# A change to a kernel

A Trainium2 kernel in raw Bass for eight cores. Each change is traced through the code before it is run; then its result is given, and at the end why.

## The inputs

From the reference program:

~~~python
kernel_name = 'mk_seq_preln_d1_jaxref_2048_523892'
def setup_inputs(seed: int = 0):
    np.random.seed(seed)
    _w = jnp.asarray
    def _L0_attn_setup():
        import jax, jax.numpy as jnp
        import numpy as np
        DIM = 2048
        N_HEAD = 16
        HEAD_DIM = DIM // N_HEAD
        key = jax.random.key(seed)
        k1, k2, k3 = jax.random.split(key, 3)
        B, N = (8, 4096)
        x = jax.random.normal(k1, (B, N, DIM), dtype=jnp.float32)
        w_qkv = jax.random.normal(k2, (3 * DIM, DIM), dtype=jnp.float32) * DIM ** (-0.5)
        w_proj = jax.random.normal(k3, (DIM, DIM), dtype=jnp.float32) * DIM ** (-0.5)
        return {'x': x, 'w_qkv': w_qkv, 'w_proj': w_proj}
    _L0_attn_in = _L0_attn_setup()
    def _L0_ffn_setup():
        import jax, jax.numpy as jnp
        import numpy as np
        LHS_BITS = 8
        RHS_BITS = 8
        def fake_quant(x, bits, axes):
            qmax = 2.0 ** (bits - 1) - 1.0
            amax = jnp.max(jnp.abs(x), axis=axes, keepdims=True)
            scale = jnp.where(amax > 0, amax / qmax, jnp.ones_like(amax))
            q = jnp.clip(jnp.round(x / scale), -qmax, qmax) * scale
            return x + jax.lax.stop_gradient(q - x)
        key = jax.random.key(seed)
        k1, k2, k3 = jax.random.split(key, 3)
        B, S, D, F = (4, 2048, 2048, 2048)
        x = jax.random.normal(k1, (B, S, D), dtype=jnp.float32)
        kernel = jax.random.normal(k2, (D, F), dtype=jnp.float32) * (1.0 / np.sqrt(D))
        bias = jax.random.normal(k3, (F,), dtype=jnp.float32) * 0.02
        return {'x': x, 'kernel': kernel, 'bias': bias}
    _L0_ffn_in = _L0_ffn_setup()
    _d = {
        "L0_attn_x": _L0_attn_in["x"],
        "L0_attn_w_qkv": _L0_attn_in["w_qkv"],
        "L0_attn_w_proj": _L0_attn_in["w_proj"],
        "L0_ffn_kernel": _L0_ffn_in["kernel"],
        "L0_ffn_bias": _L0_ffn_in["bias"],
    }
    _x0 = _d["L0_attn_x"]
    _d["L0_attn_x"] = jax.random.normal(jax.random.fold_in(jax.random.key(seed), 1), (1, 8192, 2048), dtype=_x0.dtype)
    del _x0
    return _d
~~~

## The kernel

This version passes the check below. Parts that the changes do not touch are left out, as marked.

~~~python
import numpy as np
import ml_dtypes
import concourse.bass as bass
import concourse.mybir as mybir
from concourse.bass_utils import run_bass_kernel_spmd
BF = ml_dtypes.bfloat16
F32 = mybir.dt.float32
BF16 = mybir.dt.bfloat16
F16 = mybir.dt.float16
I16 = mybir.dt.int16
I8 = mybir.dt.int8
AF = mybir.ActivationFunctionType
ALU = mybir.AluOpType
AX = mybir.AxisListType
NL, D, H, HD, E = 1024, 2048, 16, 128, 6144
NT, NC, NE, NG = 8, 16, 48, 32
SCALE = float(HD) ** -0.5
EPS = 1e-5
GUARD = 1e-30
Q = 1.0 / 127.0
MAGIC = 12582912.0
NW, NX = 6, 4
HEADE, SE0, NP = 4, 6, 18
TAILE = NE - SE0 - 2 * NP
VT = 6
JOBS = ([(e, 0) for e in range(HEADE)] + [(e, 1) for e in range(HEADE)]
        + [(e, h) for e in range(HEADE, SE0) for h in range(2)]
        + [(e, 0) for e in range(NE - TAILE, NE)]
        + [(e, 1) for e in range(NE - TAILE, NE)])
NJ = len(JOBS)
JIDX = {jb: j for j, jb in enumerate(JOBS)}
NH = 2 * SE0
NQ = NJ - TAILE
P0 = TAILE
Y0 = P0 + 32
NS = Y0 + 32
YORD = ([(k, u) for u in range(4) for k in range(2)]
        + [(k, u) for k in range(2, NT) for u in range(4)])
YIDX = {ku: y for y, ku in enumerate(YORD)}
L0, LP = P0 + 5, 6
LASTF = ((0, 2), (2, 3), (3, 4))
LASTC = ((1536, 1792), (1792, 2048), (0, 512), (512, 1024), (1024, 1536))
SLOTB = (0, 1, 5)
def _qbank(j):
    if j >= NQ:
        return SLOTB[(j - NQ) % 3]
    if j >= NH:
        return (j - NH) % 3
    return {8: 5, 9: 1, 10: 3, 11: 2}.get(j, j % 5)
QBANK = [_qbank(j) for j in range(NJ)]
QPREV = [max([i for i in range(j) if QBANK[i] == QBANK[j]], default=None)
         for j in range(NJ)]
def wslot(e):
    if e < NW:
        return e
    if e < NW + NX:
        return e
    return (e - NW - NX) % NW
def wcount(e):
    return 16 * (1 + sum(wslot(i) == wslot(e) for i in range(e)))
PSTEPS = [(0, 0), (5, 1), (9, 2), (15, 3), (19, 4)]
PANEL = {(29 * i + a) // 4: (i, k) for i in range(NC // 2) for a, k in PSTEPS}
SETS = ((0, 1, 2), (4, 3, 5))
ORDER = (1, 5, 6, 2, 7, 3, 4)
def prod(p, m):
    return 7 * p + ORDER.index(m) + 1
def build_program():
    nc = bass.Bass("TRN2", target_bir_lowering=False,
                   dynamic_dma_scratch_size=8192)
    d_xatt = nc.dram_tensor("x_att", [NL, D], F32, kind="ExternalInput").ap()
    d_xres = nc.dram_tensor("x_res", [NL, D], F32, kind="ExternalInput").ap()
    d_wqkv = nc.dram_tensor("wqkv", [128 * NE, D], F32, kind="ExternalInput").ap()
    d_wp = nc.dram_tensor("wp", [512, 8192], F32, kind="ExternalInput").ap()
    d_wk = nc.dram_tensor("wk", [D, D], F32, kind="ExternalInput").ap()
    d_bias = nc.dram_tensor("bias", [1, D], F32, kind="ExternalInput").ap()
    d_ident = nc.dram_tensor("ident", [128, 128], F16, kind="ExternalInput").ap()
    d_idb = nc.dram_tensor("idb", [128, 128], BF16, kind="ExternalInput").ap()
    d_neg = nc.dram_tensor("neg", [128, 128], BF16, kind="ExternalInput").ap()
    d_out = nc.dram_tensor("out", [NL, D], F32, kind="ExternalOutput").ap()
    d_kq = nc.dram_tensor("kq_spill", [512, 8192], I8).ap()
    d_ks = nc.dram_tensor("ks_spill", [1, D], F32).ap()
    d_bq = nc.dram_tensor("bq_spill", [1, D], F32).ap()
    BASE = 8448
    def A(name, shape, dt, offset):
        return nc.alloc_sbuf_tensor_at(name, shape, dt, offset=BASE + offset)
# ... lines 86 to 91 left out
    wqb = [A(f"wqb{i}", [128, 2048], BF16,
             offset=180224 + 4096 * i if i < NW else 98304 + 4096 * (i - NW))
           for i in range(NW + NX)]
    tA = {m: A(f"tA{m}", [128, 4096], F16, offset=o)
          for m, o in ((1, 131072), (2, 139264), (4, 147456))}
    wS = [A(f"wS{m}", [128, 1024], BF16, offset=155648 + 2048 * m)
          for m in range(4)]
    part2 = A("part2", [128, 512], F32, offset=208896)
# ... lines 100 to 139 left out
    def cc(i, n=1):
        return cols[:, i:i + n]
    C_BN = [0, 24]
    C_BN2 = [48, 72]
    C_MV = [96 + 2 * t for t in range(8)]
    C_RS = [112 + t for t in range(8)]
    C_NB = [120 + t for t in range(8)]
    C_KA, C_KS, C_KR = 128, 129, 130
    C_NM = [164, 168]
    C_DEN = [180, 184]
    C_RD = [188, 192]
    C_MV2 = [196 + 2 * t for t in range(8)]
    C_NMU = [212 + t for t in range(8)]
    C_RS2 = [220 + t for t in range(8)]
    C_AM = [228 + t for t in range(8)]
    C_SC = [287 + t for t in range(8)]
    C_RR = [244 + t for t in range(8)]
    C_SX = [252 + t for t in range(8)]
    C_YM = [260, 262]
    C_SY = [268 + t for t in range(8)]
    C_RY = [276 + t for t in range(8)]
    C_EPS = 284
    C_NHALF = 285
    pF = [nc.alloc_psum_tensor(f"pF{i}", [128, 512], F32) for i in range(6)]
    pH = [nc.alloc_psum_tensor(f"pH{i}", [128, 1024], F16) for i in range(2)]
# ... lines 165 to 168 left out
    def S_(name):
        if name not in sems:
            sems[name] = nc.semaphore(name).__enter__()
            cnt[name] = 0
        return sems[name]
    def inc(instr, name, k=1):
        h = S_(name)
        instr.then_inc(h, k)
        cnt[name] += k
        return (name, cnt[name])
    def wt(eng, handle):
        eng.wait_ge(S_(handle[0]), handle[1])
    def xr_half(b, h):
        c0 = 8192 * h + 1024 * b
        return xr[:, c0:c0 + 1024]
    def xr_quarter(b, u):
        c0 = 8192 * (u // 2) + 1024 * b + 512 * (u % 2)
        return xr[:, c0:c0 + 512]
    def xr_cols(b, c0, c1):
        o = 8192 * (c0 // 1024) + 1024 * b + c0 % 1024
        return xr[:, o:o + c1 - c0]
    def xr_tile(b):
        return xr.rearrange("p (h b c) -> p b h c", h=2, b=8)[:, b, :, :]
    def y_int(k):
        return yI[:, 2048 * k:2048 * (k + 1)]
    def halves(tile):
        return tile.rearrange("p (h c) -> p h c", h=2)
    def qkv_dst(e, h):
        T = (qT, kT, vT)[e // 16]
        return T.rearrange("p (x i t) -> p i x t", x=512, i=16, t=2)[
            :, e % 16, 256 * h:256 * h + 256, :]
    def qkv_src(j):
        return pF[QBANK[j]][:, :].rearrange("p (x t) -> p x t", x=256, t=2)
    def at_dst(t, hb):
        n0 = 128 * (t % 4)
        return aT.rearrange("p (h c n) -> p h c n", h=2, c=NC)[
            :, t // 4, 8 * hb:8 * hb + 8, n0:n0 + 128]
    def piece_dst(t, i):
        n0 = 128 * (t % 4) + 32 * i
        return aT.rearrange("p (h c n) -> p h c n", h=2, c=NC)[:, 1, :, n0:n0 + 32]
    def piece_cols(t):
        c0 = 96 + 32 * (t - VT)
        m2 = hst[:, c0:c0 + 8].rearrange("p (i k) -> p i k", i=4)
        return c0, m2, hst[:, c0 + 8:c0 + 12], hst[:, c0 + 12:c0 + 16]
    def pair_cols(p):
        return SE0 + 2 * p, SE0 + 2 * p + 1
    def pair_scale(p):
        return SCALE if SE0 + 2 * p < 16 else 1.0
    def bank_src(i):
        return pF[i][:, :].rearrange("p (x t) -> p x t", x=256, t=2)
    def part_src(p):
        return part[p % 2].rearrange("p (x t) -> p x t", x=256, t=2)
    def w_half(p, i, h):
        return wqb[wslot(pair_cols(p)[i])][:, 1024 * h:1024 * (h + 1)]
    def wait_pair_loaded(eng, p):
        for e in pair_cols(p):
            eng.wait_ge(S_(f"wL{wslot(e)}"), wcount(e))
    def wait_job_evac(eng, j):
        if j % 2 == 0:
            eng.wait_ge(S_("qEvV"), j // 2 + 1)
        else:
            eng.wait_ge(S_("qEvS"), j // 2 + 1)
    with nc.Block() as blk:
# ... lines 232 to 258 left out
                    kqr[ft % 2][:, :]), f"kSp{ft % 2}", 16)
                if ft % 2 == 1:
                    inc(sync.dma_start(d_ks[:, 128 * (ft - 1):128 * (ft + 1)],
                                       kRow[0:1, 0:256]), "kRs", 16)
            inc(sync.dma_start(neg[:, :], d_neg[:, :]), "cN", 16)
            def out_store(k):
                sync.wait_ge(S_("yR"), k + 1)
                if k == NT - 2:
                    sync.wait_ge(S_("yRg"), 1)
                inc(sync.dma_start(
                    d_out[128 * k:128 * (k + 1), :].rearrange(
                        "p (h c) -> p h c", h=2), xr_tile(k)), "oS", 16)
            sync.wait_ge(S_("tO"), NG)
            sync.wait_ge(S_("bSt"), 16)
            inc(sync.dma_start(bqb[:, :], d_bq.partition_broadcast(128)),
                "bqL", 16)
            sync.wait_ge(S_("kRs"), 8 * NC)
            inc(sync.dma_start(ksb[:, :], d_ks.partition_broadcast(128)),
                "ksL", 16)
            for k in range(NT - 1):
                out_store(k)
            k = NT - 1
            for i, (c0, c1) in enumerate(LASTC):
                sync.wait_ge(S_("yRq"), i + 1)
                inc(sync.dma_start(
                    d_out[128 * k:128 * (k + 1), c0:c1],
                    xr_cols(k, c0, c1)), "oS", 16)
            sync.wait_ge(S_("oS"), 16 * (NT + 4))
        @blk.gpsimd
        def _(g):
            def wq_load(e):
                inc(g.dma_start(wqb[wslot(e)][:, :],
                                d_wqkv[128 * e:128 * (e + 1), :]),
                    f"wL{wslot(e)}", 16)
            def wp_load(u, i):
                inc(g.dma_start(wpq[u][:, 2048 * i:2048 * (i + 1)],
                                d_wp[128 * u:128 * (u + 1),
                                     2048 * i:2048 * (i + 1)]),
                    f"wpL{u}", 16)
            def rstd(t):
                g.wait_ge(S_("aVar"), t + 1)
                h = inc(g.tensor_tensor(cc(C_RS[t]), cc(C_MV[t] + 1), cc(C_NHALF),
                                        ALU.pow), "aRs")
                if t < 4:
                    wt(g, h)
                    g.wait_ge(S_("aMu"), t + 1)
                    inc(g.tensor_tensor(cc(C_NB[t]), cc(C_NB[t]), cc(C_RS[t]),
                                        ALU.mult), "aRs")
            def rstd4(t):
                g.wait_ge(S_("aVar"), t + 1)
                _, m2, rs, nb = piece_cols(t)
                h = inc(g.tensor_tensor(rs, m2[:, :, 1],
                                        cc(C_NHALF).broadcast_to([128, 4]),
                                        ALU.pow), "aRs4")
                wt(g, h)
                inc(g.tensor_tensor(nb, m2[:, :, 0], rs, ALU.mult), "aRs4")
            def kq_load(u):
                if u == 0:
                    g.wait_ge(S_("kSp0"), 128)
                    g.wait_ge(S_("kSp1"), 128)
                    g.wait_ge(S_("qMM"), NJ)
                else:
                    g.wait_ge(S_("pMM"), 28 + u)
                inc(g.dma_start(kq[u][:, :], d_kq[128 * u:128 * (u + 1), :],
                                max_dma_last_dim=2048), f"kqL{u}", 16)
            g.wait_ge(S_("vNh"), 1)
            rstd(0)
            for e in range(NW):
                if e < 5:
                    g.wait_ge(S_(f"xL{e + 1}"), 16)
                wq_load(e)
                if e < 5:
                    rstd(e + 1)
                if e == 5:
                    rstd4(6)
                    rstd4(7)
            for e in range(NW, NW + NX):
                wq_load(e)
            for e in range(2):
                g.wait_ge(S_("qMM"), JIDX[(e, 1)] + 1)
                wq_load(e + NW + NX)
            for e in range(2, NW):
                g.wait_ge(S_("qMM"), JIDX[(e, 1)] + 1)
                wq_load(e + NW + NX)
            for p in range(2, NP):
                e = NW + NX + NW + 2 * (p - 2)
                if e < NE:
                    g.wait_ge(S_("sMM"), prod(p, 4))
                    wq_load(e)
                    wq_load(e + 1)
            g.wait_ge(S_("sMM"), prod(NP - 1, 5))
            wp_load(0, 0)
            wp_load(0, 1)
            g.wait_ge(S_("sMM"), prod(NP - 1, 6))
            wp_load(0, 2)
            wp_load(0, 3)
            g.wait_ge(S_("sMM"), prod(NP - 1, 4))
            for i in range(4):
                wp_load(1, i)
            g.wait_ge(S_("kQ"), NC - 1)
            wp_load(2, 0)
            wp_load(2, 1)
            g.wait_ge(S_("kQ"), NC)
            wp_load(2, 2)
            wp_load(2, 3)
            def norm(n):
                g.wait_ge(S_("vRc"), n + 1)
                e3 = Ebuf[n % 2].rearrange("p (j n) -> p j n", j=4)
                rb = cc(C_RD[n % 2], 4).unsqueeze(2).broadcast_to([128, 4, 128])
                inc(g.tensor_tensor(e3, e3, rb, ALU.mult), "gNm")
            for n in range(NG):
                norm(n)
                if n < 4:
                    g.wait_ge(S_("qMM"), JIDX[(NE - TAILE + n, 1)] + 1)
                    wp_load(3, n)
                if n == 16:
                    kq_load(0)
            for u in range(1, 4):
                kq_load(u)
            g.wait_ge(S_("bqL"), 16)
            for y in range(4 * (NT - 1)):
                k, u = YORD[y]
                cs = slice(512 * u, 512 * (u + 1))
                g.wait_ge(S_("yEv"), y + 1)
                inc(g.tensor_tensor(tt[k % 3][:, cs], tt[k % 3][:, cs], bqb[:, cs],
                                    ALU.add), "yB")
            k = NT - 2
            g.wait_ge(S_("yZ"), k + 1)
            h1 = xr_half(k, 1)
            h = inc(g.tensor_scalar(tt[k % 3][:, 1024:2048], y_int(k)[:, 1024:2048],
                                    cc(C_SY[k]), None, ALU.mult), "gS")
            wt(g, h)
            inc(g.tensor_tensor(h1, h1, tt[k % 3][:, 1024:2048], ALU.add), "yRg")
        @blk.scalar
        def _(s):
            def norm(t):
                s.wait_ge(S_("aRs"), 2 * t + 2)
                inc(s.activation(abuf[t % 4][:, :], xbuf[t][:, :], AF.Identity,
                                 bias=cc(C_NB[t]), scale=cc(C_RS[t])), "aN")
            def norm4(t):
                s.wait_ge(S_("aRs4"), 2 * (t - VT) + 2)
                s.wait_ge(S_("aT"), 2 * (t - 3))
                _, _, rs, nb = piece_cols(t)
                for i in range(4):
                    cs = slice(512 * i, 512 * (i + 1))
                    inc(s.activation(abuf[t % 4][:, cs], xbuf[t][:, cs], AF.Identity,
                                     bias=nb[:, i:i + 1], scale=rs[:, i:i + 1]), "aN4")
            def at_evac(t):
                s.wait_ge(S_("aT"), 2 * t + 2)
                src = pH[1][:, :].rearrange("p (c n) -> p c n", c=8)
                inc(s.copy(at_dst(t, 1), src), "aEvS")
            def q_evac(j):
                e, h = JOBS[j]
                s.wait_ge(S_("qMM"), j + 1)
                if e < 16:
                    inc(s.activation(qkv_dst(e, h), qkv_src(j), AF.Copy,
                                     scale=SCALE), "qEvS" if j % 2 else "qEvV")
                else:
                    inc(s.copy(qkv_dst(e, h), qkv_src(j)), "qEvS")
            def u_seed(p):
                b1, b2, _ = SETS[p % 2]
                s.wait_ge(S_("sMM"), prod(p, 1))
                if p >= 2:
                    s.wait_ge(S_("sC12"), p - 1)
                else:
                    wait_job_evac(s, (9, 10)[p])
                inc(s.copy(pF[b2][:, :], pF[b1][:, :]), "sU1")
            def m5_part(p):
                s.wait_ge(S_("sMM"), prod(p, 5))
                inc(s.activation(part[p % 2][:, :], pB[p % 2], AF.Copy,
                                 scale=pair_scale(p)), "sP5")
            def u2_seed(p):
                _, b2, b3 = SETS[p % 2]
                s.wait_ge(S_("sMM"), prod(p, 6))
                if p < 2:
                    wait_job_evac(s, (11, 8)[p])
                inc(s.copy(pF[b3][:, :], pF[b2][:, :]), "sU2")
            def c11(p):
                e1, _ = pair_cols(p)
                if e1 == 16:
                    s.wait_ge(S_("bSt"), 16)
                s.wait_ge(S_("sMM"), prod(p, 2))
                inc(s.activation(qkv_dst(e1, 0), bank_src(SETS[p % 2][0]), AF.Copy,
                                 scale=pair_scale(p)), "sC11")
            def u3_part(p):
                s.wait_ge(S_("sMM"), prod(p, 7))
                if p >= 1:
                    s.wait_ge(S_("sC22"), p)
                inc(s.activation(part2[:, :], pF[SETS[p % 2][2]][:, :], AF.Copy,
                                 scale=pair_scale(p)), "sU3")
            def c21(p):
                _, e2 = pair_cols(p)
                s.wait_ge(S_("sMM"), prod(p, 4))
                inc(s.activation(qkv_dst(e2, 0), bank_src(SETS[p % 2][2]), AF.Copy,
                                 scale=pair_scale(p)), "sC21")
            def exps(g):
                s.wait_ge(S_("vMx"), g + 1)
                if g >= 2:
                    s.wait_ge(S_("vTr"), g - 1)
                for j in range(4):
                    cs = slice(128 * j, 128 * (j + 1))
                    i = s.activation(Ebuf[g % 2][:, cs], pF[3 + g % 2][:, cs],
                                     AF.Exp, bias=cc(C_NM[g % 2] + j),
                                     accum_out=cc(C_DEN[g % 2] + j))
                inc(i, "sEx")
            def mask(g):
                if g == 0:
                    s.wait_ge(S_("cN"), 16)
                    s.wait_ge(S_("sC12"), NP)
                if g >= 2:
                    s.wait_ge(S_("sEx"), g - 1)
                inc(s.copy(pF[3 + g % 2].rearrange("p (j n) -> p j n", j=4),
                           neg[:, :].unsqueeze(1).broadcast_to([128, 4, 128])), "sMk")
            def xres_load(b):
                s.wait_ge(S_("tS"), 4 * b + 4)
                s.wait_ge(S_("vP"), 2 * b + 2)
                inc(s.dma_start(
                    xr_tile(b), d_xres[128 * b:128 * (b + 1), :].rearrange(
                        "p (h c) -> p h c", h=2)), f"xrL{b}", 16)
            def st_evac(g):
                s.wait_ge(S_("tO"), g + 1)
                inc(s.copy(sT[:, 512 * g:512 * (g + 1)], pF[2][:, :]), "sSt")
            def lt_evac(n):
                s.wait_ge(S_("lT"), n + 1)
                inc(s.copy(xqT[:, 1024 * n:1024 * (n + 1)], pL), "lE")
            def l_center(b, h):
                cs = slice(1024 * h, 1024 * (h + 1))
                if h == 0:
                    s.wait_ge(S_("lMu"), b + 1)
                    if b >= 1:
                        s.wait_ge(S_("lQ"), 2 * b)
                inc(s.activation(zb[:, cs], xr_half(b, h), AF.Identity,
                                 bias=cc(C_NMU[b])), "lC")
            def l_rstd(b):
                h = inc(s.activation(cc(C_RS2[b]), cc(C_MV2[b] + 1), AF.Ln,
                                     bias=cc(C_EPS)), "sS")
                wt(s, h)
                inc(s.activation(cc(C_RS2[b]), cc(C_RS2[b]), AF.Exp,
                                 scale=-0.5), "lRs")
            def l_round(b, h):
                cs = slice(1024 * h, 1024 * (h + 1))
                if h == 0:
                    s.wait_ge(S_("lR"), b + 1)
                inc(s.activation(zb[:, cs], zb[:, cs], AF.Copy,
                                 bias=MAGIC, scale=cc(C_RR[b])), "lZ")
            def y_round(k):
                s.wait_ge(S_("yS"), k + 1)
                inc(s.activation(y_int(k), tt[k % 3][:, :], AF.Relu,
                                 scale=cc(C_RY[k])), "yZ")
# ... lines 508 to 523 left out
            for j in range(5, NH, 2):
                q_evac(j)
            for p in range(NP):
                u_seed(p)
                m5_part(p)
# ... lines 529 to 536 left out
            for sl in range(NS + 2):
                if 1 <= sl <= TAILE and (NQ + sl - 1) % 2 == 1:
                    q_evac(NQ + sl - 1)
                b, r = (sl - L0) // LP, (sl - L0) % LP
# ... lines 541 to 547 left out
                b2, r2 = (sl - L0 - 7) // LP, (sl - L0 - 7) % LP
                if 0 <= b2 < NT and r2 in (0, 2):
                    lt_evac(2 * b2 + r2 // 2)
                if 2 <= sl < NG + 2:
                    st_evac(sl - 2)
                if sl < NG and sl % 4 == 3:
                    xres_load(sl // 4)
                if sl + 2 < NG:
                    mask(sl + 2)
                if 0 <= b < NT and r == 0:
                    l_rstd(b)
                r = sl - Y0 - 5
                if r in (3, 4):
                    y_round(r - 3)
                if r >= 8 and r % 4 == 0 and r // 4 < NT - 1:
                    y_round(r // 4)
            k = NT - 1
# ... lines 565 to 570 left out
        def _(v):
            def stats(t):
# ... lines 573 to 580 left out
                wt(v, h)
                inc(v.tensor_scalar(cc(C_MV[t] + 1), cc(C_MV[t] + 1), EPS, None,
                                    ALU.add), "aVar")
                if t < 4:
                    inc(v.tensor_scalar(cc(C_NB[t]), cc(C_MV[t]), -1.0, None,
                                        ALU.mult), "aMu")
            def norm(t):
                v.wait_ge(S_("aRs"), t + 5)
                v.wait_ge(S_("aT"), 2 * (t - 3))
                inc(v.tensor_scalar(abuf[t % 4][:, :], xbuf[t][:, :], cc(C_MV[t]),
                                    cc(C_RS[t]), ALU.subtract, ALU.mult), "aN")
            def stats4(t):
                v.wait_ge(S_(f"xL{t}"), 16)
# ... lines 594 to 610 left out
                wt(v, h)
                h0 = inc(v.tensor_scalar(m2[0:32, :, 0], m2[0:32, :, 0], -1.0, None,
                                         ALU.mult), "vS")
                h1 = inc(v.tensor_scalar(m2[0:32, :, 1], m2[0:32, :, 1], EPS, None,
                                         ALU.add), "vS")
                wt(v, h0)
# ... lines 617 to 621 left out
            def x_transp(t):
                for i in range(4):
                    v.wait_ge(S_("aN4"), 4 * (t - VT) + i + 1)
                    inc(v.transpose(piece_dst(t, i),
                                    abuf[t % 4][:, 512 * i:512 * (i + 1)]), "aTd")
            def at_evac(t, both=False):
                v.wait_ge(S_("aT"), 2 * t + 1)
                src = pH[0][:, :].rearrange("p (c n) -> p c n", c=8)
                inc(v.tensor_copy(at_dst(t, 0), src), "aEvV")
                if both:
                    v.wait_ge(S_("aT"), 2 * t + 2)
                    src = pH[1][:, :].rearrange("p (c n) -> p c n", c=8)
                    inc(v.tensor_copy(at_dst(t, 1), src), "aEvS")
            def q_evac(j):
                e, h = JOBS[j]
                v.wait_ge(S_("qMM"), j + 1)
                if e < 16:
                    inc(v.tensor_scalar(qkv_dst(e, h), qkv_src(j), SCALE, None,
                                        ALU.mult), "qEvV")
                else:
                    inc(v.tensor_copy(qkv_dst(e, h), qkv_src(j)), "qEvV")
            def scale_of(amax, sc, rc, name):
                h = inc(v.tensor_scalar(sc, amax, Q, GUARD, ALU.mult, ALU.max),
                        "vS")
                wt(v, h)
                return inc(v.reciprocal(rc, sc), name)
            def bias_max():
                v.wait_ge(S_("bL"), 16)
                h = inc(v.reduce_max(cc(C_KA), bia[:, :], AX.X,
                                     apply_absolute_value=True), "vS")
                wt(v, h)
                return scale_of(cc(C_KA), cc(C_KS), cc(C_KR), "vS")
            def bias_round(h):
                wt(v, h)
                return inc(v.tensor_scalar(bia[:, :], bia[:, :],
                                           cc(C_KR), MAGIC, ALU.mult, ALU.add),
                           "vS")
            def bias_back(h):
                wt(v, h)
                inc(v.tensor_scalar(bia[:, :], bia[:, :], MAGIC,
                                    cc(C_KS), ALU.subtract, ALU.mult), "bQ")
            def k_max(ft):
                v.wait_ge(S_(f"kL{ft % 2}"), 16 * (ft // 2 + 1))
                c0 = 128 * (ft % 2)
                w3 = wkf[ft % 2].rearrange("p (c n) -> p n c", c=NC)
                return inc(v.reduce_max(kM[:, c0:c0 + 128], w3, AX.X,
                                        apply_absolute_value=True), "vS")
# ... lines 669 to 693 left out
                                          kSm[0:32, 40:56]), "vS")
                wt(v, h)
                h = inc(v.tensor_copy(
                    kE.rearrange("p (j n) -> p j n", j=16),
                    kSm[:, 40:56].unsqueeze(2).broadcast_to([128, 16, 32])),
                    "vS")
                wt(v, h)
                if i >= 1:
                    v.wait_ge(S_("kRs"), 16 * i)
                return inc(v.transpose(kRow[:, :], kE[:, :]), "vS")
            def k_quant(ft, h):
                wt(v, h)
                if ft >= 2:
                    v.wait_ge(S_(f"kSp{ft % 2}"), 16 * (ft // 2))
                c0 = 256 + 128 * (ft % 2)
                rb = kRow[:, c0:c0 + 128].unsqueeze(1).broadcast_to([128, NC, 128])
                inc(v.tensor_tensor(kqr[ft % 2].rearrange("p (c n) -> p c n", c=NC),
                                    wkf[ft % 2].rearrange("p (c n) -> p c n", c=NC),
                                    rb, ALU.mult), "kQ")
            kh = {}
            def panel(spot):
                if spot not in PANEL:
                    return
                i, k = PANEL[spot]
                if k < 2:
                    kh[k] = k_max(2 * i + k)
                elif k == 2:
                    kh[2] = k_scale(i, kh[0], kh[1])
                else:
                    k_quant(2 * i + k - 3, kh[2])
            def x_sum(m):
                a11, a21, a12, a22 = (aT[:, 4096 * i:4096 * (i + 1)]
                                      for i in range(4))
                if m == 2:
                    v.wait_ge(S_("vSx"), 1)
                elif m == 4:
                    v.wait_ge(S_("vSx"), 2)
                elif m == 3:
                    v.wait_ge(S_("qMM"), NH)
                    v.wait_ge(S_("vSx"), 3)
                out, i0, i1 = {
                    1: (tA[1][:, :], a12, a11),
                    2: (tA[2][:, :], a22, tA[1][:, :]),
                    4: (tA[4][:, :], a21, tA[2][:, :]),
                    3: (a12, a22, a12)}[m]
                inc(v.tensor_tensor(out, i0, i1, ALU.subtract), "vSx")
            def x_back():
                a12, a22 = (aT[:, 4096 * i:4096 * (i + 1)] for i in (2, 3))
                v.wait_ge(S_("sMM"), prod(NP - 1, 7))
                inc(v.tensor_tensor(a12, a22, a12, ALU.subtract), "vXb")
            def w_sum(p, m):
                a11, a12 = w_half(p, 0, 0), w_half(p, 0, 1)
                a21, a22 = w_half(p, 1, 0), w_half(p, 1, 1)
                if m == 0:
                    wait_pair_loaded(v, p)
                elif m == 1:
                    v.wait_ge(S_("wS"), 4 * p + 1)
                elif m == 3:
                    v.wait_ge(S_("wS"), 4 * p + 2)
                if p >= 1:
                    v.wait_ge(S_("sMM"), prod(p - 1, (5, 6, 7, 3)[m]))
                i0, i1, op = ((a21, a22, ALU.add),
                              (wS[0][:, :], a11, ALU.subtract),
                              (a11, a21, ALU.subtract),
                              (a12, wS[1][:, :], ALU.subtract))[m]
                inc(v.tensor_tensor(wS[m][:, :], i0, i1, op), "wS")
            def c22(p):
                e1, e2 = pair_cols(p)
                if e1 == 16:
                    v.wait_ge(S_("bSt"), 16)
                v.wait_ge(S_("sMM"), prod(p, 5))
                v.wait_ge(S_("sU3"), p + 1)
                inc(v.scalar_tensor_tensor(
                    qkv_dst(e2, 1), pB[p % 2].rearrange(
                        "p (x t) -> p x t", x=256, t=2), pair_scale(p),
                    part2.rearrange("p (x t) -> p x t", x=256, t=2),
                    ALU.mult, ALU.add), "sC22")
            def c12(p):
                e1, _ = pair_cols(p)
                v.wait_ge(S_("sMM"), prod(p, 3))
                v.wait_ge(S_("sP5"), p + 1)
                inc(v.scalar_tensor_tensor(
                    qkv_dst(e1, 1), bank_src(SETS[p % 2][1]), pair_scale(p),
                    part_src(p), ALU.mult, ALU.add), "sC12")
            def row_max(g):
                v.wait_ge(S_("tS"), g + 1)
                inc(v.tensor_reduce(
                    cc(C_NM[g % 2], 4),
                    pF[3 + g % 2].rearrange("p (j n) -> p j n", j=4), AX.X,
                    ALU.max, negate=True), "vMx")
            def a_recip(g):
                v.wait_ge(S_("sEx"), g + 1)
                if g >= 2:
                    v.wait_ge(S_("gNm"), g - 1)
                inc(v.reciprocal(cc(C_RD[g % 2], 4), cc(C_DEN[g % 2], 4)),
                    "vRc")
            def a_transp(g):
                v.wait_ge(S_("gNm"), g + 1)
                if g == 0:
                    v.wait_ge(S_("kRs"), 8 * NC)
                if g >= 2:
                    v.wait_ge(S_("tO"), g - 1)
                inc(v.transpose(aTT[g % 2][:, :], Ebuf[g % 2][:, :]), "vTr")
            def v8_evac(m):
                v.wait_ge(S_("vP"), m + 1)
                if m >= 4:
                    v.wait_ge(S_("tO"), 2 * m - 6)
                inc(v.tensor_copy(
                    V8[(m // 2) % 2][:, 1024 * (m % 2):1024 * (m % 2) + 1024],
                    pV), "vE")
            def p_evac(b, u):
                v.wait_ge(S_("pMM"), 4 * b + u + 1)
                if u == 0:
                    v.wait_ge(S_(f"xrL{b}"), 16)
                xq4 = xr_quarter(b, u)
                h = inc(v.tensor_tensor(xq4, pF[SLOTB[(P0 + 4 * b + u) % 3]][:, :], xq4,
                                        ALU.add), "pEv")
                wt(v, h)
                return inc(v.bn_stats(cc(C_BN2[b % 2] + 6 * u, 6), xq4), "vS")
            def l_mean(b, h):
                wt(v, h)
                h = inc(v.bn_aggr(cc(C_MV2[b], 2), cc(C_BN2[b % 2], 24)), "vS")
                wt(v, h)
                inc(v.tensor_scalar(cc(C_NMU[b]), cc(C_MV2[b]), -1.0, None,
                                    ALU.mult), "lMu")
            def l_max(b, h):
                cs = slice(1024 * h, 1024 * (h + 1))
                v.wait_ge(S_("lC"), 2 * b + h + 1)
                return inc(v.reduce_max(cc(C_AM[b] + 8 * h), zb[:, cs], AX.X,
                                        apply_absolute_value=True), "vS")
            def l_scale(b, h0, h1):
                wt(v, h0)
                wt(v, h1)
                h = inc(v.tensor_tensor(cc(C_AM[b]), cc(C_AM[b]),
                                        cc(C_AM[b] + 8), ALU.max), "vS")
                wt(v, h)
                scale_of(cc(C_AM[b]), cc(C_SC[b]), cc(C_RR[b]), "lR")
                v.wait_ge(S_("lRs"), b + 1)
                inc(v.tensor_tensor(cc(C_SX[b]), cc(C_SC[b]), cc(C_RS2[b]),
                                    ALU.mult), "lSx")
            def l_quant(b, h):
                cs = slice(1024 * h, 1024 * (h + 1))
                v.wait_ge(S_("lZ"), 2 * b + h + 1)
                if b >= 1:
                    v.wait_ge(S_("lT"), 2 * b - 1 + h)
                inc(v.tensor_scalar(qx[:, cs], zb[:, cs], MAGIC, None,
                                    ALU.subtract), "lQ")
            def y_evac(k, u):
                y = YIDX[(k, u)]
                v.wait_ge(S_("yMM"), y + 1)
                if u == 0:
                    v.wait_ge(S_("lSx"), k + 1)
                if k == 0 and u == 0:
                    v.wait_ge(S_("ksL"), 16)
                cs = slice(512 * u, 512 * (u + 1))
                return inc(v.scalar_tensor_tensor(
                    tt[k % 3][:, cs], pF[y % 4][:, :], cc(C_SX[k]),
                    ksb[:, cs], ALU.mult, ALU.mult), "yEv")
            def y_bias(h, cs):
                wt(v, h)
                t7 = tt[(NT - 1) % 3][:, cs]
                return inc(v.tensor_tensor(t7, t7, bqb[:, cs], ALU.add), "vS")
            def y_scale(k):
                v.wait_ge(S_("yB"), YIDX[(k, 3)] + 1)
                h = inc(v.reduce_max(cc(C_YM[k % 2]), tt[k % 3][:, :], AX.X),
                        "vS")
                wt(v, h)
                scale_of(cc(C_YM[k % 2]), cc(C_SY[k]), cc(C_RY[k]), "yS")
            def y_add_half(k):
                v.wait_ge(S_("yZ"), k + 1)
                h0 = xr_half(k, 0)
                inc(v.scalar_tensor_tensor(h0, y_int(k)[:, 0:1024], cc(C_SY[k]), h0,
                                           ALU.mult, ALU.add), "yR")
            def y_add(k):
                v.wait_ge(S_("yZ"), k + 1)
                inc(v.scalar_tensor_tensor(xr_tile(k), halves(y_int(k)),
                                           cc(C_SY[k]), xr_tile(k), ALU.mult,
                                           ALU.add), "yR")
            inc(v.memset(cc(C_EPS), EPS), "aVar0")
            inc(v.memset(cc(C_NHALF), -0.5), "vNh")
            inc(v.memset(aTT[0][:, :], 0.0), "vZ")
            stats(0)
            stats(1)
            at_evac(0)
            stats(2)
            at_evac(1)
            stats(3)
            at_evac(2, both=True)
            stats(4)
            at_evac(3)
            norm(4)
            q_evac(0)
            stats(5)
            at_evac(4)
            norm(5)
            at_evac(5)
            stats4(6)
            stats4(7)
            x_transp(6)
            x_transp(7)
            v.wait_ge(S_("qEvV"), 2)
            for j in range(4, NH, 2):
                q_evac(j)
                if j >= 6:
                    x_sum({6: 1, 8: 2, 10: 4}[j])
                if j == 8:
                    w_sum(0, 0)
                    w_sum(0, 1)
            x_sum(3)
            w_sum(0, 2)
            w_sum(0, 3)
            for p in range(NP):
                if p + 1 < NP:
                    w_sum(p + 1, 0)
                    w_sum(p + 1, 1)
                panel(3 * p)
                c22(p)
                if p + 1 < NP:
                    w_sum(p + 1, 2)
                panel(3 * p + 1)
                if p == 0:
                    h_b = bias_max()
                elif p == 2:
                    h_b = bias_round(h_b)
                elif p == 4:
                    bias_back(h_b)
                elif p == NP - 1:
                    x_back()
                c12(p)
                if p + 1 < NP:
                    w_sum(p + 1, 3)
                panel(3 * p + 2)
            for j in range(NH, NQ):
                if j % 2 == 0:
                    q_evac(j)
                panel(3 * NP + j - NH)
            for sl in range(NS + 1):
                if sl < NG:
                    row_max(sl)
                if 1 <= sl <= NG:
                    a_transp(sl - 1)
                f = sl - 1
                if 0 <= f < TAILE and (NQ + f) % 2 == 0:
                    q_evac(NQ + f)
                if P0 <= f < Y0:
                    b, u = (f - P0) // 4, (f - P0) % 4
                    h_bn = p_evac(b, u)
                    if u == 3:
                        l_mean(b, h_bn)
                if sl < NG and sl % 2 == 1:
                    v8_evac(sl // 2)
                if Y0 <= f < NS - 1:
                    k, u = YORD[f - Y0]
                    h_ev = y_evac(k, u)
                    if f > Y0 and YORD[f - Y0 - 1][1] == 3:
                        y_scale(YORD[f - Y0 - 1][0])
                    if k == NT - 1:
                        h_ev = y_bias(h_ev, slice(512 * u, 512 * (u + 1)))
                    if k == NT - 1 and u >= 1:
                        if u == 1:
                            wt(v, h_ev)
                            h_y0 = inc(v.reduce_max(
                                cc(C_YM[k % 2] + 1), tt[k % 3][:, 0:1024], AX.X),
                                "vS")
                        if u == 2:
                            wt(v, h_ev)
                            h_y1 = inc(v.reduce_max(
                                cc(C_YM[k % 2] + 2), tt[k % 3][:, 1024:1536],
                                AX.X), "vS")
                if sl < NG:
                    a_recip(sl)
                b, r = (sl - L0) // LP, (sl - L0) % LP
                if 0 <= b < NT:
                    if r == 1:
                        h_l0 = l_max(b, 0)
# ... lines 969 to 973 left out
                if r in (3, 4):
                    y_add(r - 3)
                if r >= 8 and r % 4 == 0 and r // 4 < NT - 2:
                    y_add(r // 4)
                if sl == NS - 2:
# ... lines 979 to 1015 left out
        def _(tn):
# ... lines 1017 to 1027 left out
            def q_part(j, c0, c1):
                e, h = JOBS[j]
                if c0 == 0:
                    if h == 0:
                        tn.wait_ge(S_(f"wL{wslot(e)}"), wcount(e))
                    if QPREV[j] is not None:
                        wait_job_evac(tn, QPREV[j])
                    if j == NH:
                        tn.wait_ge(S_("sC11"), NP - 1)
                    elif j == NH + 1:
                        tn.wait_ge(S_("sC12"), NP - 1)
                    elif j == NH + 2:
                        tn.wait_ge(S_("sC21"), NP - 1)
                    elif j == NQ:
                        tn.wait_ge(S_("vXb"), 1)
                    elif j == NQ + 2:
                        tn.wait_ge(S_("sC21"), NP)
                for c in range(c0, c1):
                    mm = tn.matmul(pF[QBANK[j]][:, :],
                                   wqb[wslot(e)][:, 128 * c:128 * (c + 1)],
                                   aT[:, 8192 * h + 512 * c:
                                      8192 * h + 512 * (c + 1)],
                                   start=(c == 0), stop=(c == NC - 1))
                if c1 == NC:
                    inc(mm, "qMM")
            def q_tiles(j, t0, t1, a=0, b=NC):
                e, h = JOBS[j]
                tn.wait_ge(S_(f"wL{wslot(e)}"), 16)
                if t0 == 0 and QPREV[j] is not None:
                    wait_job_evac(tn, QPREV[j])
                if 4 * h + t1 <= VT:
                    tn.wait_ge(S_("aEvV"), 4 * h + t1)
                    tn.wait_ge(S_("aEvS"), 4 * h + t1)
                else:
                    tn.wait_ge(S_("aTd"), 4 * (4 * h + t1 - VT))
                for c in range(a, b):
                    c0 = 8192 * h + 512 * c
                    mm = tn.matmul(pF[QBANK[j]][:, 128 * t0:128 * t1],
                                   wqb[wslot(e)][:, 128 * c:128 * (c + 1)],
                                   aT[:, c0 + 128 * t0:c0 + 128 * t1],
                                   start=(c == 0), stop=(c == NC - 1))
                if t1 == 4 and b == NC:
                    inc(mm, "qMM")
            def product(p, m):
                b1, b2, b3 = (pF[i][:, :] for i in SETS[p % 2])
                a11, a21, t3, a22 = (aT[:, 4096 * i:4096 * (i + 1)]
                                     for i in range(4))
                w, x, bank = {
                    1: (w_half(p, 0, 0), a11, b1),
                    5: (wS[0][:, :], tA[1][:, :], pB[p % 2]),
                    6: (wS[1][:, :], tA[2][:, :], b2),
                    2: (w_half(p, 0, 1), a21, b1),
                    7: (wS[2][:, :], t3, b3),
                    3: (wS[3][:, :], a22, b2),
                    4: (w_half(p, 1, 1), tA[4][:, :], b3)}[m]
                if m == 1:
                    wait_pair_loaded(tn, p)
                    if p >= 2:
                        tn.wait_ge(S_("sC11"), p - 1)
                    else:
                        wait_job_evac(tn, (5, 4)[p])
                elif m == 5:
                    tn.wait_ge(S_("wS"), 4 * p + 1)
                    if p >= 2:
                        tn.wait_ge(S_("sC22"), p - 1)
                    elif p == 0:
                        tn.wait_ge(S_("vSx"), 1)
                        tn.wait_ge(S_("aEvV"), VT)
                        tn.wait_ge(S_("aEvS"), VT)
                elif m == 6:
                    tn.wait_ge(S_("wS"), 4 * p + 2)
                    tn.wait_ge(S_("sU1"), p + 1)
                    if p == 0:
                        tn.wait_ge(S_("vSx"), 2)
                elif m == 2:
                    tn.wait_ge(S_("sU1"), p + 1)
                elif m == 7:
                    tn.wait_ge(S_("wS"), 4 * p + 3)
                    tn.wait_ge(S_("sU2"), p + 1)
                    if p == 0:
                        tn.wait_ge(S_("vSx"), 4)
                elif m == 3:
                    tn.wait_ge(S_("wS"), 4 * p + 4)
                    tn.wait_ge(S_("sU2"), p + 1)
                else:
                    tn.wait_ge(S_("sU3"), p + 1)
                first = m in (1, 5)
                for c in range(NC // 2):
                    mm = tn.matmul(bank, w[:, 128 * c:128 * (c + 1)],
                                   x[:, 512 * c:512 * (c + 1)],
                                   start=first and c == 0, stop=c == NC // 2 - 1,
                                   skip_group_check=not first)
                inc(mm, "sMM")
            def scores(g):
                if g == 0:
                    tn.wait_ge(S_("qEvV"), NQ // 2)
                    tn.wait_ge(S_("qEvS"), NQ // 2)
                    tn.wait_ge(S_("sC11"), NP)
                    tn.wait_ge(S_("sC21"), NP)
                if g == 16:
                    tn.wait_ge(S_("qEvV"), NJ // 2)
                    tn.wait_ge(S_("qEvS"), NJ // 2)
                    tn.wait_ge(S_("sC12"), NP)
                    tn.wait_ge(S_("sC22"), NP)
                tn.wait_ge(S_("sMk"), g + 1)
                for j in range(4):
                    out = pF[3 + g % 2][:, 128 * j:128 * (j + 1)]
                    c0 = 512 * g + 128 * j
                    mm = tn.matmul(out, qT[:, c0:c0 + 128], kT[:, c0:c0 + 128],
                                   start=False, stop=True, skip_group_check=True)
                inc(mm, "tS")
            def v_transpose(m):
                if m == 0:
                    tn.wait_ge(S_("cI"), 16)
                    tn.wait_ge(S_("sC22"), NP)
                else:
                    tn.wait_ge(S_("vE"), m)
                for j in range(8):
                    c0 = 1024 * m + 128 * j
                    tr = tn.transpose(pV[:, 128 * j:128 * (j + 1)],
                                      vT[:, c0:c0 + 128], idb[:, :])
                inc(tr, "vP")
            def l_transpose(n):
                tn.wait_ge(S_("lQ"), n + 1)
                if n >= 1:
                    tn.wait_ge(S_("lE"), n)
                for j in range(8):
                    c0 = 1024 * (n % 2) + 128 * j
                    tr = tn.transpose(pL[:, 128 * j:128 * (j + 1)],
                                      qx[:, c0:c0 + 128], idb[:, :])
                inc(tr, "lT")
            def av(g):
                tn.wait_ge(S_("vTr"), g + 1)
                if g % 2 == 0:
                    tn.wait_ge(S_("vE"), g // 2 + 1)
                if g >= 1:
                    tn.wait_ge(S_("sSt"), g)
                for j in range(4):
                    cs = slice(128 * j, 128 * (j + 1))
# ... lines 1167 to 1171 left out
            def p_part(b, u, c0, c1):
# ... lines 1173 to 1182 left out
                for m in range(c0, c1):
                    if u == 0 and m == 12:
                        tn.wait_ge(S_("sSt"), 4 * b + 4)
                    mm = tn.matmul(pF[SLOTB[f % 3]][:, :],
# ... lines 1187 to 1233 left out
            def warm(n):
                for i in range(n):
                    tn.matmul(pF[5][:, :], aTT[0][:, 0:128], aTT[0][:, :],
                              start=True, stop=True)
# ... lines 1238 to 1269 left out
            q_part(11, 0, NC)
            for p in range(NP):
                for m in ORDER:
                    product(p, m)
            for j in range(NH, NQ):
                q_part(j, 0, NC)
            for sl in range(NS):
                if 1 <= sl < NG:
                    scores(sl)
                for half in range(2):
                    c0, c1 = 8 * half, 8 * half + 8
                    if sl == 0 and half == 1:
                        scores(0)
                    if half == 1 and sl < NG and sl % 2 == 1:
                        v_transpose(sl // 2)
                    b2, r2 = (sl - L0 - 6) // LP, (sl - L0 - 6) % LP
                    if half == 1 and 0 <= b2 < NT and r2 in (0, 2):
                        l_transpose(2 * b2 + r2 // 2)
                    if sl < P0:
# ... lines 1289 to 1293 left out
                    elif half == 0:
                        y_last()
                    if half == 1 and 2 <= sl <= NG + 1:
                        av(sl - 2)
    return nc
_CACHE = {}
def _host_inputs(L0_attn_x, L0_attn_w_qkv, L0_attn_w_proj, L0_ffn_kernel,
# ... lines 1301 to 1303 left out
    Wqkv = np.ascontiguousarray(
        Wqkv.reshape(NE, 128, 4, NC, 32).transpose(0, 2, 4, 3, 1)).reshape(128 * NE, D)
    Wp = np.asarray(L0_attn_w_proj, dtype=np.float32).reshape(4, 512, NC, 128)
    Wp = np.ascontiguousarray(Wp.transpose(0, 3, 2, 1)).reshape(512, 8192)
# ... lines 1308 to 1314 left out
    tok = 2 * (np.arange(128) // 32) + np.arange(128) % 2
    m[tok[:, None] == tok[None, :]] = 0.0
    neg = m.astype(BF)
    a2 = np.arange(2)
    a4 = np.arange(4)
    a8 = np.arange(8)
    a16 = np.arange(16)
    toks = (128 * a8[:, None, None] + a16[None, :, None]
            + 16 * a8[None, None, :]).reshape(-1)
    in_maps, rows_all = [], []
    for k in range(8):
        rows = (a16[None, None, :, None] * 512 + 64 * k
                + 8 * a8[:, None, None, None] + 2 * a4[None, :, None, None]
                + a2[None, None, None, :]).reshape(-1)
        rows_all.append(rows)
        xa = x[1024 * k + toks]
# ... lines 1331 to 1342 left out
def kernel(L0_attn_x, L0_attn_w_qkv, L0_attn_w_proj, L0_ffn_kernel, L0_ffn_bias):
    in_maps, rows_all = _host_inputs(L0_attn_x, L0_attn_w_qkv, L0_attn_w_proj,
                                     L0_ffn_kernel, L0_ffn_bias)
    if "p" not in _CACHE:
        _CACHE["p"] = build_program()
    res = run_bass_kernel_spmd(_CACHE["p"], in_maps, core_ids=list(range(8)))
    out = np.empty((1, 8192, 2048), dtype=np.float32)
    for k in range(8):
        out[0, rows_all[k]] = res.results[k]["out"]
    return out
~~~

## The check

Each version is built for the chip and then run in the instruction-level simulator with its race detector on. The run must end, and the outputs must be finite and agree with the reference within bounds. A version can fail by a data race, a semaphore race, a deadlock, NaN or inf, wrong values, a read of memory that it has not written, or a refusal by the build. The simulator fills memory that was never written with NaN and refuses most reads of bytes that still belong to an earlier tile.

## Change 1, to the kernel above

~~~diff
--- before.py
+++ after.py
@@ -312,6 +312,12 @@
                                         ALU.pow), "aRs4")
                 wt(g, h)
                 inc(g.tensor_tensor(nb, m2[:, :, 0], rs, ALU.mult), "aRs4")
+            def w_third(p):
+                wait_pair_loaded(g, p)
+                if p >= 1:
+                    g.wait_ge(S_("sMM"), prod(p - 1, 7))
+                inc(g.tensor_tensor(wS[2][:, :], w_half(p, 0, 0), w_half(p, 1, 0),
+                                    ALU.subtract), "wSg")
             def kq_load(u):
                 if u == 0:
                     g.wait_ge(S_("kSp0"), 128)
@@ -337,13 +343,16 @@
             for e in range(2):
                 g.wait_ge(S_("qMM"), JIDX[(e, 1)] + 1)
                 wq_load(e + NW + NX)
+            w_third(0)
             for e in range(2, NW):
                 g.wait_ge(S_("qMM"), JIDX[(e, 1)] + 1)
                 wq_load(e + NW + NX)
+            w_third(1)
             for p in range(2, NP):
-                e = NW + NX + NW + 2 * (p - 2)
-                if e < NE:
-                    g.wait_ge(S_("sMM"), prod(p, 4))
+                w_third(p)
+                e = NW + NX + NW + 2 * (p - 3)
+                if p >= 3 and e < NE:
+                    g.wait_ge(S_("sMM"), prod(p - 1, 4))
                     wq_load(e)
                     wq_load(e + 1)
             g.wait_ge(S_("sMM"), prod(NP - 1, 5))
@@ -747,14 +756,14 @@
                 if m == 0:
                     wait_pair_loaded(v, p)
                 elif m == 1:
-                    v.wait_ge(S_("wS"), 4 * p + 1)
+                    v.wait_ge(S_("wS"), 3 * p + 1)
                 elif m == 3:
-                    v.wait_ge(S_("wS"), 4 * p + 2)
+                    v.wait_ge(S_("wS"), 3 * p + 2)
                 if p >= 1:
-                    v.wait_ge(S_("sMM"), prod(p - 1, (5, 6, 7, 3)[m]))
+                    v.wait_ge(S_("sMM"), prod(p - 1, (5, 6, 0, 3)[m]))
                 i0, i1, op = ((a21, a22, ALU.add),
                               (wS[0][:, :], a11, ALU.subtract),
-                              (a11, a21, ALU.subtract),
+                              None,
                               (a12, wS[1][:, :], ALU.subtract))[m]
                 inc(v.tensor_tensor(wS[m][:, :], i0, i1, op), "wS")
             def c22(p):
@@ -900,7 +909,6 @@
                     w_sum(0, 0)
                     w_sum(0, 1)
             x_sum(3)
-            w_sum(0, 2)
             w_sum(0, 3)
             for p in range(NP):
                 if p + 1 < NP:
@@ -908,8 +916,6 @@
                     w_sum(p + 1, 1)
                 panel(3 * p)
                 c22(p)
-                if p + 1 < NP:
-                    w_sum(p + 1, 2)
                 panel(3 * p + 1)
                 if p == 0:
                     h_b = bias_max()
@@ -1087,7 +1093,7 @@
                     else:
                         wait_job_evac(tn, (5, 4)[p])
                 elif m == 5:
-                    tn.wait_ge(S_("wS"), 4 * p + 1)
+                    tn.wait_ge(S_("wS"), 3 * p + 1)
                     if p >= 2:
                         tn.wait_ge(S_("sC22"), p - 1)
                     elif p == 0:
@@ -1095,19 +1101,19 @@
                         tn.wait_ge(S_("aEvV"), VT)
                         tn.wait_ge(S_("aEvS"), VT)
                 elif m == 6:
-                    tn.wait_ge(S_("wS"), 4 * p + 2)
+                    tn.wait_ge(S_("wS"), 3 * p + 2)
                     tn.wait_ge(S_("sU1"), p + 1)
                     if p == 0:
                         tn.wait_ge(S_("vSx"), 2)
                 elif m == 2:
                     tn.wait_ge(S_("sU1"), p + 1)
                 elif m == 7:
-                    tn.wait_ge(S_("wS"), 4 * p + 3)
+                    tn.wait_ge(S_("wSg"), p + 1)
                     tn.wait_ge(S_("sU2"), p + 1)
                     if p == 0:
                         tn.wait_ge(S_("vSx"), 4)
                 elif m == 3:
-                    tn.wait_ge(S_("wS"), 4 * p + 4)
+                    tn.wait_ge(S_("wS"), 3 * p + 3)
                     tn.wait_ge(S_("sU2"), p + 1)
                 else:
                     tn.wait_ge(S_("sU3"), p + 1)
~~~

### Trace

1. The diff, hunk by hunk.
   - gpsimd gains `w_third(p)`: it reads `wqb` halves, writes `wS[2]`, waits `wL*` and `sMM`, and increments `wSg`.
   - The gpsimd load sequence gets `w_third(0)`, `w_third(1)` and `w_third(p)`. The pair-loop load index becomes `2 * (p - 3)` with the guard `p >= 3`, and its wait becomes `prod(p - 1, 4)`.
   - Vector `w_sum`: thresholds change from 4p to 3p, and the m=2 entry becomes 0/None.
   - Vector calls `w_sum(0, 2)` and `w_sum(p + 1, 2)` are removed.
   - Tensor `product`: m=5, 6 and 3 wait `wS` at 3p+1, 3p+2 and 3p+3; m=7 waits `wSg` at p+1.

2. The new operand. `g.tensor_tensor(wS[2][:, :], w_half(p, 0, 0), w_half(p, 1, 0), ALU.subtract)` takes two [128, 1024] BF16 slices and writes a [128, 1024] BF16 tile, all in SBUF. The Trainium skill's GPSIMD reference bars PSUM only, and no PSUM operand appears. The operands match the removed vector entry `(a11, a21, ALU.subtract)`: `w_half(p,0,0)` is a11 and `w_half(p,1,0)` is a21.

3. Who writes the bytes `w_third` reads? Pair 0 is columns 6 and 7 in slots 6 and 7, loaded by the unconditional `for e in range(NW, NW + NX)` loop. `wait_pair_loaded(g, p)` waits for their full counts of 16. Pair 1 is columns 8 and 9. Pair 2 is 10 and 11 (slots 0, 1, count 32), issued before `w_third(0)`. Each read thus follows a wait on a completed load.

4. Is `wS[2]` overwritten while TensorE still reads it? `w_third(p)` waits `prod(p - 1, 7)`; `ORDER.index(7)` is 4, so for p=1 the value is 5, and for p=17 it is 7*16+5 = 117. That increment sits on the last matmul of product 7, the sole reader of `wS[2]`. In the other direction, product 7 waits `wSg >= p + 1`, incremented once per pair by gpsimd alone. Both directions are covered.

5. Vector counts. For each pair, w_sum now runs m=0, 1, 3, so `wS` reaches 3p+1, 3p+2, 3p+3. For p=0 the waits are 1 for m=1 and product 5, 2 for m=3 and product 6, 3 for product 3. For p=17 they are 52, 53, 54, and the total is 54. `(5, 6, 0, 3)[m]` is evaluated only at m = 0, 1, 3, so index 0 never reaches `ORDER.index`. The `None` entry is never unpacked.

6. The removed vector block carried the wait `sMM >= prod(p, 7)`. Do later vector instructions lean on it? `c22(p)` waits `sU3 >= p + 1`, and `u3_part` waits `prod(p, 7)`. `c12(p)` has its own `prod(p, 3)`. `w_sum(p+1, 3)` waits `prod(p, 3)`. Nothing is left bare by the removal.

7. Earlier first write of `wS[2]`. It was written after `x_sum(3)`, behind `qMM >= NH` = 12. Now it follows the wait on `JIDX[(1, 1)] + 1`. JOBS starts (0..3, 0) then (0..3, 1), so that index is 5 and the wait is `qMM >= 6`. Whether another tensor shares bytes 159744 to 161791 (offset from BASE) cannot be settled: part of the allocation lines is left out. Job 5 covers half 1, whose matmuls wait on the transposes through tile 7, so tokens' staging is largely finished by then. This is only a possible hazard.

8. The gpsimd queue now blocks on compute between loads. Can early trips lock? p=1: `w_third(1)` waits for product (0, 7), which waits `wSg >= 1`, already given by `w_third(0)`. p=2: pair 2 is loaded, and product (1, 7) needs `wSg >= 2`, given. p=3: columns 12 and 13 were loaded in `range(2, NW)`; then the wait is `prod(2, 4)` = 21. Product (2, 4) needs `wSg >= 3` through product 7, given by the p=2 trip. So early trips advance.

9. Load trips by hand, with e = 10 + 6 + 2(p - 3).
   - p=2: e=14, guard false, no load.
   - p=3: e=16, 17 into slots 0 and 1, after `prod(2, 4)`. Pair 2 held these slots; its seven products are finished, and they waited on every weight sum that reads the slots, `wSg` included. The overwrite is ordered.
   - p=5: `w_third(5)` needs columns 16, 17, loaded at p=3. Good.
   - p=10: e=30, 31, that is pair 12, needed two trips later.
   - p=15: e=40, 41, which is pair 17, before `w_third(17)`.
   - p=17: e=44, 45, the last trip of `range(2, NP)` with NP = 18.

10. Which columns must be loaded? NE = 48 and TAILE = 48 - 6 - 36 = 6, so the tail is 42..47. The old index at p=17 was 16 + 2*15 = 46, loading 46 and 47. The new loop stops at 45, although `range(2, NP)` is unchanged. Is there another load for 46 and 47? After the loop, gpsimd goes straight to `g.wait_ge(S_("sMM"), prod(NP - 1, 5))` and `wp_load(0, 0)`. Every `wq_load` call is printed inside the gpsimd function: 0..5, 6..9, 10..15, then 16..45. Columns 46 and 47 have no load there.

11. Who waits for them? JOBS index NH = 12 begins the tail's half 0, so j=16 is (46, 0). `q_part(16, 0, NC)` executes `tn.wait_ge(S_(f"wL{wslot(e)}"), wcount(e))`. `wslot(46)` = 36 % 6 = 0. Slot 0's users are 0, 10, 16, 22, 28, 34, 40, 46, so `wcount(46)` = 16 * 8 = 128. The loads given raise `wL0` seven times to 112. TensorE therefore stops at j=16 for good.

12. Is j=16 reached? Products finish through p=17, with `wSg` at 18. Jobs 12..15 use columns 42..45, loaded at p=16 and p=17. Job 16 then waits 128 against 112. Vector's `q_evac(16)` waits `qMM >= 17`, scalar's later work waits on scores, and gpsimd's `norm(0)` waits `vRc`, which follows scores. Nothing can release `wL0`.

13. A side check: dropping the `prod(17, 4)` wait lets `wp_load(0, 0)` start after `prod(17, 5)`. Its own wait marks product 5 finished, and the later pieces wait for products 6 and 4. `wpq` addresses are left out, so overlap is not determined.

14. Weighing: the handoff of `wS[2]` is well ordered, while the unproved aliasing in steps 7 and 13 is merely possible. The shifted load index loses columns 46 and 47 on every schedule, leaving `wL0` at 112 against a wait of 128. The forecast is a hang at TensorE's job 16.

Verdict before the run: it deadlocks (chance of passing: 2 in 100).

### Result

The version deadlocked.

~~~text
DeadlockException: Deadlock detected!
simulate(): machine quiescent with 5 timeline(s) still parked — deadlock:
  Core 0: PE is stuck at I-4807 (EventSemaphore, just before kernel.py:1052): wL0 (Sem132) is 112 and must be >= 128. Everything found on this core that adds to it has run; PL I-385 (DMACopy, kernel.py:290) is the last in program order.
  Core 0: SP is stuck at I-192 (EventSemaphore, just before kernel.py:273): tO (Sem121) is 0 and must be >= 32. PE I-4930 (Matmult, kernel.py:1174) would add 1, but comes 123 instructions after I-4807, where PE is stuck; 31 more instructions would add to it.
  Core 0: PL is stuck at I-418 (EventSemaphore, just before kernel.py:377): vRc (Sem148) is 0 and must be >= 1. DVE I-2087 (Reciprocal, kernel.py:797) would add 1, but comes 5 instructions after I-2082, where DVE is stuck; 31 more instructions would add to it.
  Core 0: DVE is stuck at I-2082 (EventSemaphore, just before kernel.py:651): qMM (Sem109) is 16 and must be >= 17. PE I-4824 (Matmult, kernel.py:1052) would add 1, but comes 17 instructions after I-4807, where PE is stuck; 7 more instructions would add to it.
  Core 0: ACT is stuck at I-870 (EventSemaphore, just before kernel.py:426): qMM (Sem109) is 16 and must be >= 18. PE I-4824 (Matmult, kernel.py:1052) would add 1, but comes 17 instructions after I-4807, where PE is stuck; 7 more instructions would add to it.
~~~

## Trying a fix

Steps 10 and 11 found it. PE's wait on wL0, 112 against 128, is `wcount(46)` at job 16; PL I-385 was the last load. A repair must issue columns 46 and 47 after `prod(NP - 1, 4)`, since pair 17 holds slots 0 and 1.

~~~diff
--- before.py
+++ after.py
@@ -356,4 +356,7 @@
                     wq_load(e)
                     wq_load(e + 1)
+            g.wait_ge(S_("sMM"), prod(NP - 1, 4))
+            wq_load(NE - 2)
+            wq_load(NE - 1)
             g.wait_ge(S_("sMM"), prod(NP - 1, 5))
             wp_load(0, 0)
~~~

The two loads bring wL0 and wL1 to 128, so jobs 16 and 17 can start. The wait for 126 products puts them behind every reader of columns 40 and 41, and restores the old order before `wp_load(0, 0)`. No product needs these columns, so the wait closes no cycle. Left over is the earlier first write of `wS[2]`, whose neighbours are not printed; job 5's wait likely covers it. Chance of passing: 93 in 100.

The patched version passed the check.

The pass confirms that the two loads release `wL0` and `wL1`; the patched version was not run on a chip. The patch cures the fault and keeps `w_third` for all 18 pairs. "PL I-385 was the last load" is true only for `wL0`: loads up to column 45 follow it. For column 46, "after `prod(NP - 1, 4)`" is one product later than slot 0 needs. The cover by job 5 was a guess at left-out lines.

## Why change 1 failed

A wait that counts all loads of a slot needs every one of those loads issued; the rule comes from the code. Before the change the old index `2 * (p - 2)` met it, as its trip p = 17 reached columns 46 and 47. On a chip (not run) the wait would likewise never be met: the Trainium skill's hang page lists unsatisfiable semaphore waits as a cause.

The trace in hindsight. Steps 10 and 11 decided it. Step 2's "bars PSUM only" holds for where an operand may lie, but is too wide for the page as a whole: the same GPSIMD page also says that the compiler back end rejects the exact integer add on 64-bit tiles and that DMA transpose is HWDGE-only. Neither limit touches this BF16 subtract. Step 12's "scalar's later work waits on scores" is false for the stop: ACT is parked in `q_evac`, on the count of jobs.

Steps 7 and 13 rested on left-out allocation lines, and 7 also guessed that staging was "largely finished". The patched version keeps the early `wS[2]` write, and no race was reported there in the simulator. Its added wait on `prod(NP - 1, 4)` also stands before `wp_load(0, 0)` again, removing doubt 13.

To carry over. When a load loop's index, guard or range is changed, list the columns of its first and last trips and compare each slot's load count with every `wcount` wait on that slot.
